# A change to a kernel

A Trainium2 kernel in raw Bass. Each change is traced through the code before it is run; then its result is given, and at the end why.

## The inputs

From the reference program:

~~~python
kernel_name = 'mk_adj_seq_d1_adj_r2_9c2efb'
~~~

The reference program's inputs, by name, type and shape:

~~~text
x: float32 [128, 64, 128]
adj: float32 [128, 64, 64]
L0_gnn_We1: float32 [256, 128]
L0_gnn_be1: float32 [128]
L0_gnn_ge: float32 [128]
L0_gnn_bge: float32 [128]
L0_gnn_We2: float32 [128, 128]
L0_gnn_be2: float32 [128]
L0_gnn_Wn1: float32 [256, 128]
L0_gnn_bn1: float32 [128]
L0_gnn_gn: float32 [128]
L0_gnn_bgn: float32 [128]
L0_gnn_Wn2: float32 [128, 128]
L0_gnn_bn2: float32 [128]
~~~

## The kernel

This version passes the check below. Parts that the changes do not touch are left out, as marked.

~~~python
from contextlib import ExitStack
import numpy as np
import concourse.bass as bass
from concourse import mybir
F32 = mybir.dt.float32
F32R = mybir.dt.float32r
I32 = mybir.dt.int32
ALU = mybir.AluOpType
ACT = mybir.ActivationFunctionType
AXX = mybir.AxisListType.X
B, N, D = 128, 64, 128
PAIRS = B // 2
QUADS = PAIRS // 2
EPS = 1e-5
UNITS = 16
TILES = 8
K_B, K_A, K_S = 0, 64, 96
K_ROWS = 114
SLOT = 32
GS = 132
RUNS = ((0, 3), (3, 6), (6, 8), (8, 11), (11, 14), (14, 16))
RUN_LAG = 1
U_RING = 3
Z_RING = 8
X_RING = 4
NEWTON_C = (0.5 ** (1 / 3), 1.0, 2.0)
R_SCALE = 16.0
RSQRT_MAGIC = 0x5F3759DF - 2 ** 23 / 3
XT, XA, XB, XN, XW = 0, 128, 256, 384, 512
XCOLS = 576
W_A, W_B, BE1_R, GE_R, BGE_R, BE1_C = 0, 128, 256, 384, 512, 640
W1_COLS = 641
WN_A, WN_B, WE2T, BE2_BC, BN1_R, BN2_R, WN2, GN_C, BGN_C = 0, 128, 256, 384, 512, 640, 768, 896, 897
W2_COLS = 898
C_ID, C_MASK, C_ONES, C_ROWS = 0, 128, 384, 512
CONST_COLS = 528
class Quad:
    def __init__(self, c):
        self.c = c
    def __add__(self, d):
        return Quad(self.c + d)
    def __sub__(self, d):
        return Quad(self.c - d)
    def exists(self):
        return 0 <= self.c < QUADS
    def ring(self, n):
        return self.c % n
    def count(self, each=1):
        return (self.c + 1) * each
    def slot_count(self, n, each=16):
        return (self.c // n + 1) * each
    def unit(self, u):
        return self.c * UNITS + u
    def unit_count(self, u):
        return self.unit(u) + 1
    def run_count(self, r):
        return self.c * len(RUNS) + r + 1
def schedule(iteration):
    for c in range(QUADS + 2):
        iteration(Quad(c))
def build(nc, xw, w1_in, w2_in, const_in, select_in, out):
    ctx = ExitStack()
    with ctx:
        def sb(name, shape, dt=F32):
            return ctx.enter_context(nc.sbuf_tensor(name, shape, dt))
        def pb(name, shape):
            return ctx.enter_context(nc.psum_tensor(name, shape, F32))
        def sem(name):
            return ctx.enter_context(nc.semaphore(name))
        def dram(name, shape):
            return nc.dram_tensor(name, shape, F32, kind="Internal").ap()
# ... lines 72 to 75 left out
        w2 = sb("w2", [128, W2_COLS])
        const = sb("const", [128, CONST_COLS])
        select = sb("select", [128, 16 * N])
        ident = const[:, C_ID:C_ID + 128]
# ... lines 80 to 82 left out
        rowmask = const[:, C_ROWS:C_ROWS + 16].rearrange("q (m t) -> q m t", m=4)
        be1_r, ge_r, bge_r = (w1[:, o:o + D] for o in (BE1_R, GE_R, BGE_R))
        bn1_r, bn2_r = (w2[:, o:o + D] for o in (BN1_R, BN2_R))
        wn1 = w2[:, WN_A:WN_A + 2 * D].rearrange("q (m f) -> q m f", m=2)
        mean = sb("mean", [128, 6])
        w1c = sb("w1c", [128, 2, D])
        w_ab = sb("w_ab", [128, 2, D])
        w_h = sb("w_h", [128, D])
        be1c_col = sb("be1c_col", [128, 1])
        be1c_r = sb("be1c_r", [128, D])
        bge_s = sb("bge_s", [128, D])
        bias_hl = sb("bias_hl", [128, 4, D], F32R)
        gconst = sb("gconst", [128, 4, D])
# ... lines 96 to 98 left out
        eps = sb("eps", [128, 2])
        minus_half = sb("minus_half", [128, 2])
        newton_c = sb("newton_c", [128, 3])
        warm = sb("warm", [128, 2])
        xin = sb("xin", [128, X_RING, 2, XCOLS])
        ab = sb("ab", [128, 2, 2, D])
        ab_hl = sb("ab_hl", [128, 2, 2, 2, D], F32R)
        abT = sb("abT", [128, 2, 256])
        sq = sb("sq", [128, 2, 256])
        ve = sb("ve", [128, 2, N])
        y = sb("y", [128, 2, N])
        nt = sb("nt", [128, 2, 2, N])
        std = sb("std", [128, 2, N])
# ... lines 112 to 138 left out
        w1_loaded, w2_loaded = sem("w1_loaded"), sem("w2_loaded")
        const_loaded, select_loaded = sem("const_loaded"), sem("select_loaded")
        x_in = [sem(f"x_in{n}") for n in range(X_RING)]
# ... lines 142 to 146 left out
        centred, gmov_const, lsta_const = sem("centred"), sem("gmov_const"), sem("lsta_const")
        gconst_done = sem("gconst_done")
        fold_in, fold_full, fold_done = sem("fold_in"), sem("fold_full"), sem("fold_done")
        pool_const, ones_done = sem("pool_const"), sem("ones_done")
        abT_full, abT_done, sq_done = sem("abT_full"), sem("abT_done"), sem("sq_done")
        ab_full, ab_done, hi_done, lo_done = sem("ab_full"), sem("ab_done"), sem("hi_done"), sem("lo_done")
        v_full, ve_done, y_done = sem("v_full"), sem("ve_done"), sem("y_done")
        r_done, std_done, s_hi_done, s_done = sem("r_done"), sem("std_done"), sem("s_hi_done"), sem("s_done")
        rT_full, rT_done = sem("rT_full"), sem("rT_done")
        wsel_done, xb_done, vb_done = sem("wsel_done"), sem("xb_done"), sem("vb_done")
        u_full, z_done, g_done, sum_done = sem("u_full"), sem("z_done"), sem("g_done"), sem("sum_done")
        ms_done = [sem(f"ms_done{n}") for n in range(2)]
        mT_full, mT_done = sem("mT_full"), sem("mT_done")
        h_full, h_read, stats_done, mv_done = sem("h_full"), sem("h_read"), sem("stats_done"), sem("mv_done")
        rstd_done, n1_done, n1T_full, g2_done = sem("rstd_done"), sem("n1_done"), sem("n1T_full"), sem("g2_done")
        y_full, out_done = sem("y_full"), sem("out_done")
# ... lines 163 to 167 left out
        def _(sp):
            def load_x(k):
                if k.c >= X_RING:
                    sp.wait_ge(h_full, (k - X_RING).count())
                    sp.wait_ge(xb_done, (k - X_RING).count())
                sp.dma_start(xin[:, k.ring(X_RING)].rearrange("q a c -> q (a c)"), xw[k.c]).then_inc(x_in[k.ring(X_RING)], 16)
            def store_products(k):
                sp.wait_ge(lo_done, k.count())
                sp.dma_start(store_ab[k.c].rearrange("a m l q f -> q (a m l) f"),
                             ab_hl[:].bitcast(F32).rearrange("q a m l f -> q (a m l) f")).then_inc(ab_stored, 16)
            def load_g(k, pair):
                if k.c >= 1:
                    sp.wait_ge(z_done, (k - 1).unit_count(8 * pair + 7))
                if pair == 0:
                    sp.wait_ge(ab_stored, k.count(16))
                gv = gmov[pair][:].bitcast(F32)
                src = store_ab[k.c][pair, 1].rearrange("l (jl ph) f -> (l jl) ph f", ph=4)
                sp.dma_start(gv[K_B:K_A].rearrange("q ph (t f) -> q ph t f", t=4),
                             src.unsqueeze(2).to_broadcast([64, 4, 4, D])).then_inc(g_in[pair], 16)
                src = store_ab[k.c][pair, 0].rearrange("l (r p) f -> (l r) (p f)", p=8)
                sp.dma_start(gv[K_A:K_S].rearrange("q (h par) x -> q h (par x)", h=2),
                             src.unsqueeze(1).to_broadcast([32, 2, 8 * D])).then_inc(g_in[pair], 16)
            def store_std(k):
                sp.wait_ge(s_done, k.count())
                sp.dma_start(store_s[k.c].rearrange("a c q j -> q (a c) j"),
                             s_hl[:].bitcast(F32).rearrange("q a c j -> q (a c) j")).then_inc(s_stored, 16)
            def load_s(k, pair):
                if pair == 0:
                    sp.wait_ge(s_stored, k.count(16))
                lv = lsta[pair][:].bitcast(F32)
                sv = store_s[k.c][pair].rearrange("c (par i) j -> c par (i j)", par=2)
                for par in range(2):
                    sp.dma_start(lv[K_S:K_S + 16, par],
                                 sv[:, par].rearrange("c (tl x) -> c tl x", tl=4)).then_inc(l_in[pair], 16)
            def store_rT(k):
                sp.wait_ge(rT_done, k.count())
                sp.dma_start(store_r[k.c].rearrange("p q e -> q p e"), rT[:]).then_inc(r_stored, 16)
            def load_r(k):
                sp.wait_ge(r_stored, k.count(16))
                sp.dma_start(rwa[k.ring(2)][:].rearrange("q s e -> q (s e)"),
                             store_r[k.c].rearrange("p (jl s) e -> (p jl) (s e)", s=4)).then_inc(r_in[k.ring(2)], 16)
            def store_out(k):
                sp.wait_ge(out_done, k.count())
                sp.dma_start(out_v[k.c], outs[:, k.ring(2)]).then_inc(out_stored[k.ring(2)], 16)
            sp.dma_start(w1[:], w1_in).then_inc(w1_loaded, 16)
            load_x(Quad(0))
            sp.dma_start(const[:], const_in).then_inc(const_loaded, 16)
            sp.dma_start(select[:], select_in).then_inc(select_loaded, 16)
            load_x(Quad(1))
            sp.dma_start(w2[:], w2_in).then_inc(w2_loaded, 16)
            store_products(Quad(0))
            load_g(Quad(0), 0)
# ... lines 220 to 226 left out
            def iteration(k):
                if k.exists():
                    load_g(k, 1)
                    load_s(k, 1)
                if (k - 2).exists():
                    store_out(k - 2)
                if (k + 1).exists():
                    store_std(k + 1)
                    store_rT(k + 1)
                    load_r(k + 1)
                    load_g(k + 1, 0)
                    load_s(k + 1, 0)
                if (k + 3).exists():
                    load_x(k + 3)
                if (k + 2).exists():
                    store_products(k + 2)
            schedule(iteration)
            for n in range(2):
                sp.wait_ge(out_stored[n], QUADS // 2 * 16)
        @block.gpsimd
        def _(pool):
            def squares(k):
                pool.wait_ge(abT_done, k.count())
                if (k - 1).exists():
                    pool.wait_ge(v_full, (k - 1).count())
                nc.gpsimd.tensor_tensor(sq[:], abT[:], abT[:], ALU.mult).then_inc(sq_done, 1)
            def split(k):
                pool.wait_ge(ab_done, k.count())
                if (k - 1).exists():
                    pool.wait_ge(ab_stored, (k - 1).count(16))
                nc.gpsimd.tensor_copy(ab_hl[:, :, :, 0], ab[:]).then_inc(hi_done, 1)
                pool.wait_ge(hi_done, k.count())
                nc.gpsimd.tensor_tensor(ab_hl[:, :, :, 1], ab[:], ab_hl[:, :, :, 0].bitcast(F32),
                                        ALU.subtract).then_inc(lo_done, 1)
            def newton(k):
                pool.wait_ge(y_done, k.count())
                done = 0
                def step(ins):
                    nonlocal done
                    done += 1
                    ins.then_inc(newton_step, 1)
                    pool.wait_ge(newton_step, (k - 2).count(11) + done)
                for n in range(3):
                    step(nc.gpsimd.tensor_tensor(nt[:, 0], y[:], y[:], ALU.mult))
                    step(nc.gpsimd.tensor_tensor(nt[:, 1], nt[:, 0], ve[:], ALU.mult))
                    step(nc.gpsimd.tensor_tensor(nt[:, 0], newton_c[:, n:n + 1].unsqueeze(2).to_broadcast([128, 2, N]), nt[:, 1],
                                                 ALU.subtract))
                    if n < 2:
                        step(nc.gpsimd.tensor_tensor(y[:], y[:], nt[:, 0], ALU.mult))
                pool.wait_ge(rT_full, (k - 1).count())
                nc.gpsimd.tensor_tensor(r[:].rearrange("q jl a h -> q a jl h"),
                                        y[:].rearrange("q a (jl h) -> q a jl h", h=2),
                                        nt[:, 0].rearrange("q a (jl h) -> q a jl h", h=2), ALU.mult).then_inc(r_done, 1)
            def deviations(k):
                pool.wait_ge(r_done, k.count())
                if (k - 1).exists():
                    pool.wait_ge(s_stored, (k - 1).count(16))
                v = ve[:].rearrange("q a (jl h) -> q a jl h", h=2)
                rv = r[:].rearrange("q jl a h -> q a jl h")
# ... lines 286 to 301 left out
            def node_bias(k):
                pool.wait_ge(ms_done[1], k.count())
                if (k - 1).exists():
                    pool.wait_ge(h_read, (k - 1).count())
                nc.gpsimd.tensor_tensor(vb[:], v_r[:].unsqueeze(1).to_broadcast([128, 2, D]),
                                        ms[:, :, D:D + 1].to_broadcast([128, 2, D]), ALU.mult).then_inc(pool_vb, 1)
                pool.wait_ge(pool_vb, k.count())
                nc.gpsimd.tensor_tensor(vb[:], vb[:], bn1_r.unsqueeze(1).to_broadcast([128, 2, D]),
                                        ALU.add).then_inc(vb_done, 1)
            def residual(k):
                if (k - 2).exists():
                    pool.wait_ge(out_done, (k - 2).count())
                nc.gpsimd.tensor_tensor(xb[:, k.ring(2)], xin[:, k.ring(X_RING), :, XN:XN + D],
                                        bn2_r.unsqueeze(1).to_broadcast([128, 2, D]), ALU.add).then_inc(xb_done, 1)
            def normalise(k):
                pool.wait_ge(mv_done, k.count())
                nc.gpsimd.tensor_tensor(vpe[:], mv[:, :, 1], eps[:], ALU.add).then_inc(pool_rstd, 1)
                pool.wait_ge(pool_rstd, k.count())
                nc.gpsimd.tensor_tensor(rstd[:], vpe[:], minus_half[:], ALU.pow).then_inc(rstd_done, 1)
                pool.wait_ge(rstd_done, k.count())
                if (k - 1).exists():
                    pool.wait_ge(n1T_full, (k - 1).count())
                nc.gpsimd.tensor_tensor(n1[:], hpre[:], rstd[:].unsqueeze(2).to_broadcast([128, 2, D]),
                                        ALU.mult).then_inc(n1_done, 1)
            nc.gpsimd.memset(wsel[0][:], 0.0).then_inc(pool_const, 1)
            nc.gpsimd.memset(eps[:], EPS).then_inc(pool_const, 1)
            nc.gpsimd.memset(minus_half[:], -0.5).then_inc(pool_const, 1)
            for n, c in enumerate(NEWTON_C):
                nc.gpsimd.memset(newton_c[:, n:n + 1], 3 * c * c).then_inc(pool_const, 1)
            nc.gpsimd.memset(g[:, :, :, D:D + 1], 1.0).then_inc(ones_done, 1)
            squares(Quad(0))
            pool.wait_ge(pool_const, 6)
            pool.wait_ge(const_loaded, 16)
            split(Quad(0))
            squares(Quad(1))
            select_weights(Quad(0))
            deviations(Quad(0))
            split(Quad(1))
            nc.gpsimd.memset(wsel[1][:], 0.0).then_inc(pool_const, 1)
            pool.wait_ge(pool_const, 7)
            pool.wait_ge(w2_loaded, 16)
            def iteration(k):
                if (k + 1).exists():
                    newton(k + 1)
                    deviations(k + 1)
                    select_weights(k + 1)
                if (k - 1).exists():
                    if k.c == 1:
                        pool.wait_ge(fold_done, 1)
                    node_bias(k - 1)
                if (k + 2).exists():
                    squares(k + 2)
                if (k - 1).exists():
                    residual(k - 1)
                    normalise(k - 1)
                if (k + 2).exists():
                    split(k + 2)
            schedule(iteration)
        @block.scalar
        def _(act):
            def copy_abT(k):
                act.wait_ge(abT_full, k.count())
                if (k - 1).exists():
                    act.wait_ge(v_full, (k - 1).count())
                    act.wait_ge(sq_done, (k - 1).count())
                nc.scalar.activation(abT[:, 0], p[:, 0:256], ACT.Identity, bias=be1c_col[:])
                nc.scalar.copy(abT[:, 1], p[:, 256:512]).then_inc(abT_done, 1)
            def copy_ab(k, src):
                act.wait_ge(ab_full, k.count())
                if (k - 1).exists():
                    act.wait_ge(lo_done, (k - 1).count())
                nc.scalar.copy(ab[:].rearrange("q a m f -> q (a m f)"), src).then_inc(ab_done, 1)
            def copy_rT(k):
                act.wait_ge(rT_full, k.count())
                if (k - 1).exists():
                    act.wait_ge(r_stored, (k - 1).count(16))
                src = (p[:, 256:384] if k.c else first_r).rearrange("q (pt tq p) -> q p tq pt", pt=8, tq=4)
                nc.scalar.copy(rT[:].rearrange("q p (tq pt) -> q p tq pt", tq=4), src).then_inc(rT_done, 1)
            def copy_messages(k, pair):
                act.wait_ge(sum_done, k.run_count(3 * pair + 2))
                if (k - 1).exists():
                    act.wait_ge(mT_full, (k - 1).count())
                    act.wait_ge(vb_done, (k - 1).count())
                nc.scalar.copy(ms[:, pair, 0:D + 1], msg[:, 0:D + 1]).then_inc(ms_done[pair], 1)
            def copy_mT(k):
                act.wait_ge(mT_full, k.count())
                if (k - 1).exists():
                    act.wait_ge(h_full, (k - 1).count())
                nc.scalar.copy(mT[:].rearrange("q a f -> q (a f)"), p[:, 0:256]).then_inc(mT_done, 1)
            def node_gelu(k):
                act.wait_ge(n1T_full, k.count())
                if (k - 1).exists():
                    act.wait_ge(y_full, (k - 1).count())
                nc.scalar.activation(g2T[:].rearrange("q a f -> q (a f)"), p[:, 0:256], ACT.Gelu,
                                     bias=w2[:, BGN_C:BGN_C + 1], scale=w2[:, GN_C:GN_C + 1]).then_inc(g2_done, 1)
            def edge_gelu(k, u):
                act.wait_ge(z_done, k.unit_count(u))
                slot = u % Z_RING
                nc.scalar.activation(g[:, slot, :, 0:D], z[:, slot], ACT.Gelu).then_inc(g_done, 1)
            def lsta_constants(n):
                nc.scalar.copy(lsta[n][:], select[:].unsqueeze(1).to_broadcast([128, 2, 16 * N])).then_inc(lsta_const, 1)
            def gmov_constants(n):
                nc.scalar.copy(gmov[n][K_S:128], gconst[K_S:128].rearrange("q t f -> q (t f)").unsqueeze(1)
                               .to_broadcast([32, 4, 4 * D])).then_inc(gmov_const, 1)
            act.wait_ge(pool_const, 6)
            nc.scalar.activation(warm[:], eps[:], ACT.Gelu)
            act.wait_ge(select_loaded, 16)
            lsta_constants(0)
            act.wait_ge(centred, 1)
            copy_abT(Quad(0))
            copy_ab(Quad(0), first_ab[0])
# ... lines 413 to 415 left out
            copy_rT(Quad(0))
            act.wait_ge(gconst_done, 1)
            for n in range(2):
                gmov_constants(n)
            act.wait_ge(w2_loaded, 16)
            def iteration(k):
                for u in range(UNITS):
                    if k.exists():
                        if u == 0 and k.c == 0:
                            act.wait_ge(ones_done, 1)
                        edge_gelu(k, u)
                    if u == 1 and (k - 1).exists():
                        copy_messages(k - 1, 1)
                    if u == 3 and (k + 2).exists():
                        copy_abT(k + 2)
                    if u == 5:
                        if (k + 1).exists():
                            act.wait_ge(rT_full, (k + 1).count())
                        if (k - 1).exists():
                            copy_mT(k - 1)
                        if (k + 1).exists():
                            copy_rT(k + 1)
                    if u == 10 and k.exists():
                        copy_messages(k, 0)
                    if u == 11 and (k + 2).exists():
                        copy_ab(k + 2, p[:])
                    if u == 13 and (k - 1).exists():
                        node_gelu(k - 1)
            schedule(iteration)
        @block.vector
        def _(dve):
            steps = [0]
            def link(ins):
                steps[0] += 1
                ins.then_inc(dve_step, 1)
                dve.wait_ge(dve_step, steps[0])
            def variance(k):
                dve.wait_ge(v_full, k.count())
                if (k - 1).exists():
                    dve.wait_ge(s_done, (k - 1).count())
                nc.vector.tensor_scalar(ve[:].rearrange("q a j -> q (a j)"), p[:, 256:256 + 2 * N] if k.c else first_v, 0.0, EPS,
                                        ALU.max, ALU.add).then_inc(ve_done, 1)
            def first_guess(k):
                dve.wait_ge(ve_done, k.count())
                nc.vector.tensor_scalar(y[:].bitcast(I32), ve[:].bitcast(I32), -0.5, float(RSQRT_MAGIC), ALU.mult,
                                        ALU.add).then_inc(y_done, 1)
            def first_newton():
                dve.wait_ge(y_done, 1)
                for n, c in enumerate(NEWTON_C):
                    link(nc.vector.scalar_tensor_tensor(out=nt[:, 0], in0=y[:], scalar=-1.0, in1=y[:],
                                                        op0=ALU.mult, op1=ALU.mult))
                    link(nc.vector.tensor_tensor(nt[:, 1], nt[:, 0], ve[:], ALU.mult))
                    if n < 2:
                        link(nc.vector.scalar_tensor_tensor(out=y[:], in0=nt[:, 1], scalar=3 * c * c, in1=y[:],
                                                            op0=ALU.add, op1=ALU.mult))
                    else:
                        for a in range(2):
                            last = nc.vector.scalar_tensor_tensor(
                                out=r[:, :, a],
                                in0=nt[:, 1, a].rearrange("q (jl h) -> q jl h", h=2), scalar=3 * c * c,
                                in1=y[:, a].rearrange("q (jl h) -> q jl h", h=2), op0=ALU.add, op1=ALU.mult)
                        last.then_inc(r_done, 1)
            def node_sum(k):
                dve.wait_ge(h_full, k.count())
                dve.wait_ge(vb_done, k.count())
                if (k - 1).exists():
                    dve.wait_ge(n1_done, (k - 1).count())
                nc.vector.tensor_tensor(hpre[:].rearrange("q a f -> q (a f)"), p[:, 0:256],
                                        vb[:].rearrange("q a f -> q (a f)"), ALU.add).then_inc(h_read, 1)
            def node_stats(k):
                dve.wait_ge(h_read, k.count())
                nc.vector.bn_stats(stats[:, 0], hpre[:, 0])
                nc.vector.bn_stats(stats[:, 1], hpre[:, 1]).then_inc(stats_done, 1)
            def node_mean(k):
                nc.vector.bn_aggr(mv[:, 0], stats[:, 0])
                nc.vector.bn_aggr(mv[:, 1], stats[:, 1]).then_inc(mv_done, 1)
            def finish(k):
                dve.wait_ge(y_full, k.count())
                dve.wait_ge(xb_done, k.count())
                if (k - 2).exists():
                    dve.wait_ge(out_stored[k.ring(2)], (k - 2).slot_count(2))
                nc.vector.tensor_tensor(outs[:, k.ring(2)].rearrange("q a f -> q (a f)"), p[:, 0:256],
                                        xb[:, k.ring(2)].rearrange("q a f -> q (a f)"), ALU.add).then_inc(out_done, 1)
            def scale(k, u):
                dve.wait_ge(u_full, k.unit_count(u))
                if u == 0:
                    dve.wait_ge(r_in[k.ring(2)], k.slot_count(2))
                s, tq = divmod(u, 4)
                rv = rwa[k.ring(2)][:, s, TILES * tq:TILES * (tq + 1)]
                nc.vector.tensor_tensor(z[:, u % Z_RING], up[k.unit(u) % U_RING][:],
                                        rv.unsqueeze(2).to_broadcast([128, TILES, D]), ALU.mult).then_inc(z_done, 1)
            dve.wait_ge(w1_loaded, 16)
            w1v = w1[:, W_A:W_A + 2 * D].rearrange("q (m f) -> q m f", m=2)
            nc.vector.reduce_sum(mean[:, 0:2], w1v, axis=AXX)
            link(nc.vector.reduce_sum(mean[:, 2:3], be1_r, axis=AXX))
            link(nc.vector.tensor_scalar(mean[:, 0:3], mean[:, 0:3], 1.0 / D, None, ALU.mult))
            nc.vector.tensor_scalar(be1c_col[:], w1[:, BE1_C:BE1_C + 1], mean[:, 2:3], None, ALU.subtract)
            nc.vector.tensor_scalar(w1c[:, 0], w1v[:, 0], mean[:, 0:1], None, ALU.subtract)
            link(nc.vector.tensor_scalar(w1c[:, 1], w1v[:, 1], mean[:, 1:2], 1.0 / 64, ALU.subtract, ALU.mult))
            nc.vector.scalar_tensor_tensor(out=w_ab[:, 0], in0=w1c[:, 0], scalar=1 / R_SCALE, in1=ge_r,
                                           op0=ALU.mult, op1=ALU.mult)
            nc.vector.scalar_tensor_tensor(out=w_ab[:, 1], in0=w1c[:, 1], scalar=64 / R_SCALE, in1=ge_r,
                                           op0=ALU.mult, op1=ALU.mult).then_inc(centred, 1)
            nc.vector.tensor_scalar(bge_s[:], bge_r, 1 / R_SCALE ** 2, None, ALU.mult)
            link(nc.vector.tensor_scalar(be1c_r[:], be1_r, mean[:, 2:3], None, ALU.subtract))
            link(nc.vector.scalar_tensor_tensor(out=be1c_r[:], in0=be1c_r[:], scalar=1 / R_SCALE, in1=ge_r,
                                                op0=ALU.mult, op1=ALU.mult))
            sources = ((0, bge_s[:]), (2, be1c_r[:]))
            for m, src in sources:
# ... lines 525 to 528 left out
            link(last)
            dve.wait_ge(const_loaded, 16)
            q = slice(K_S, 128)
            bias = [bias_hl[q, m].bitcast(F32) for m in range(4)]
# ... lines 533 to 539 left out
            for tl in range(4):
                last = nc.vector.scalar_tensor_tensor(out=gconst[q, tl], in0=bias[1], scalar=rowmask[q, 1, tl:tl + 1],
                                                      in1=gconst[q, tl], op0=ALU.mult, op1=ALU.add)
            last.then_inc(gconst_done, 1)
            variance(Quad(0))
            first_guess(Quad(0))
            first_newton()
            variance(Quad(1))
            first_guess(Quad(1))
            dve.wait_ge(w2_loaded, 16)
            nc.vector.reduce_sum(mean[:, 3:5], wn1, axis=AXX)
            link(nc.vector.reduce_sum(mean[:, 5:6], bn1_r, axis=AXX))
            link(nc.vector.tensor_scalar(mean[:, 3:6], mean[:, 3:6], 1.0 / D, None, ALU.mult))
            nc.vector.tensor_scalar(w_h[:], wn1[:, 0], mean[:, 3:4], None, ALU.subtract)
            nc.vector.tensor_scalar(bn1_r, bn1_r, mean[:, 5:6], None, ALU.subtract)
            nc.vector.tensor_scalar(wn1[:, 1], wn1[:, 1], mean[:, 4:5], None, ALU.subtract).then_inc(fold_in, 1)
            def iteration(k):
                for u in range(UNITS):
                    if k.exists():
                        scale(k, u)
                    if u == 0 and k.c == 0:
                        dve.wait_ge(fold_full, 1)
                        nc.vector.tensor_copy(wc[:], p[:, 0:D])
                        nc.vector.tensor_copy(v_r[:], p[:, D:2 * D]).then_inc(fold_done, 1)
                    if u == 2 and (k - 2).exists():
                        finish(k - 2)
                    if u == 10:
                        if (k + 2).exists():
                            dve.wait_ge(v_full, (k + 2).count())
                        if (k - 1).exists():
                            node_sum(k - 1)
                        if (k + 2).exists():
                            variance(k + 2)
                    if u == 11:
                        if (k - 1).exists():
                            node_stats(k - 1)
                        if (k + 2).exists():
                            first_guess(k + 2)
                        if (k - 1).exists():
                            dve.wait_ge(stats_done, (k - 1).count())
                            node_mean(k - 1)
            schedule(iteration)
        @block.tensor
        def _(pe):
            def feature_products(k):
                pe.wait_ge(x_in[k.ring(X_RING)], k.slot_count(X_RING))
                xT = xin[:, k.ring(X_RING), :, XT:XT + 128]
                nc.tensor.matmul(p[:, 0:256], w1c[:, 0], xT, start=True, stop=True)
                nc.tensor.matmul(p[:, 256:512], w1c[:, 1], xT, start=True, stop=True).then_inc(abT_full, 1)
            def node_products(k, dst):
                for a in range(2):
                    nc.tensor.matmul(dst[:, 256 * a:256 * a + D], xin[:, k.ring(X_RING), a, XA:XA + 128], w_ab[:, 0],
                                     start=True, stop=True)
                    last = nc.tensor.matmul(dst[:, 256 * a + D:256 * a + 2 * D], xin[:, k.ring(X_RING), a, XB:XB + 128],
                                            w_ab[:, 1], start=True, stop=True)
                last.then_inc(ab_full, 1)
            def variances(k, dst):
                pe.wait_ge(sq_done, k.count())
                for a in range(2):
                    for t in range(3):
                        for par in range(2):
                            s = slice(128 * a + 64 * par, 128 * a + 64 * par + 64)
                            left, right = ((abT[:, 0, s], abT[:, 1, s]), (sq[:, 0, s], ones_a), (ones_b, sq[:, 1, s]))[t]
                            last = nc.tensor.matmul(dst[64 * par:64 * par + 64, N * a:N * a + N], left, right,
                                                    start=(t == 0), stop=(t == 2))
                last.then_inc(v_full, 1)
            def transpose_r(k, dst):
                pe.wait_ge(r_done, k.count())
                nc.tensor.transpose(dst, r[:].rearrange("q jl a h -> q (jl a h)"), ident).then_inc(rT_full, 1)
            def u_product(k, u):
                pair = u // 8
                if u % 8 == 0:
                    pe.wait_ge(g_in[pair], k.count(32))
                    pe.wait_ge(l_in[pair], k.count(32))
                n = k.unit(u)
                if n >= U_RING:
                    pe.wait_ge(z_done, k.unit_count(u - U_RING))
                h, tq = divmod(u % 8, 4)
                for par in range(2):
                    selector = lsta[pair][0:K_ROWS, par, 256 * tq:256 * tq + 256].rearrange("q (e h) -> q h e", h=2)
                    last = nc.tensor.matmul(up[n % U_RING][:, 4 * par:4 * par + 4, :].rearrange("q t f -> q (t f)"),
                                            selector[:, h], gmov[pair][0:K_ROWS, 2 * h + par, :],
                                            start=True, stop=True)
                last.then_inc(u_full, 1)
# ... lines 624 to 642 left out
            def transpose_messages(k):
                for a in range(2):
                    pe.wait_ge(ms_done[a], k.count())
                for a in range(2):
                    last = nc.tensor.transpose(p[:, 128 * a:128 * a + 128], ms[:, a, 0:D], ident)
                last.then_inc(mT_full, 1)
            def node_hidden(k):
                pe.wait_ge(mT_done, k.count())
                for a in range(2):
                    o = p[:, 128 * a:128 * a + 128]
                    nc.tensor.matmul(o, mT[:, a], wc[:], start=True, stop=False)
                    last = nc.tensor.matmul(o, xin[:, k.ring(X_RING), a, XT:XT + 128], w_h[:], start=False, stop=True)
                last.then_inc(h_full, 1)
            def transpose_n1(k):
                pe.wait_ge(n1_done, k.count())
                for a in range(2):
                    last = nc.tensor.transpose(p[:, 128 * a:128 * a + 128], n1[:, a], ident)
                last.then_inc(n1T_full, 1)
            def node_output(k):
                pe.wait_ge(g2_done, k.count())
                for a in range(2):
                    last = nc.tensor.matmul(p[:, 128 * a:128 * a + 128], g2T[:, a], w2[:, WN2:WN2 + D],
                                            start=True, stop=True)
                last.then_inc(y_full, 1)
            pe.wait_ge(centred, 1)
            feature_products(Quad(0))
            node_products(Quad(0), first_ab[0])
            pe.wait_ge(abT_done, 1)
            feature_products(Quad(1))
            pe.wait_ge(const_loaded, 16)
            variances(Quad(0), first_v)
            node_products(Quad(1), first_ab[1])
            transpose_r(Quad(0), first_r)
            pe.wait_ge(abT_done, 2)
            variances(Quad(1), p[:, 256:384])
            pe.wait_ge(gmov_const, 2)
            def iteration(k):
                nxt, two, prev, old = (k + 1).exists(), (k + 2).exists(), k - 1, k - 2
                for run, (first, end) in enumerate(RUNS):
                    for u in range(first, end):
                        if k.exists():
                            if k.unit(u) == 1:
                                pe.wait_ge(ab_done, 2)
                            if k.unit(u) == 2:
                                pe.wait_ge(rT_done, 1)
                            u_product(k, u)
                    if run == 0 and k.c == 0:
                        pe.wait_ge(w2_loaded, 16)
                        pe.wait_ge(fold_in, 1)
                        pe.wait_ge(ve_done, 2)
                        nc.tensor.matmul(p[:, 0:D], w2[:, WE2T:WE2T + D], wn1[:, 1], start=True, stop=True)
                        nc.tensor.matmul(p[:, D:2 * D], w2[:, BE2_BC:BE2_BC + D], wn1[:, 1], start=True,
                                         stop=True).then_inc(fold_full, 1)
                    if run == 0 and old.exists():
                        node_output(old)
                    if run == 1 and two:
                        if old.exists():
                            pe.wait_ge(out_done, old.count())
                        elif k.c == 0:
                            pe.wait_ge(fold_done, 1)
                        else:
                            pe.wait_ge(ab_done, (k + 1).count())
                        feature_products(k + 2)
                    if run == 2:
                        if two:
                            pe.wait_ge(abT_done, (k + 2).count())
                        elif old.exists():
                            pe.wait_ge(out_done, old.count())
                        if prev.exists():
                            transpose_messages(prev)
                        if nxt:
                            transpose_r(k + 1, p[:, 256:384])
                    if run == 3:
                        if prev.exists():
                            pe.wait_ge(mT_done, prev.count())
                        if nxt:
                            pe.wait_ge(rT_done, (k + 1).count())
                        if prev.exists():
                            node_hidden(prev)
                        if two:
                            variances(k + 2, p[:, 256:384])
                    if run == 4 and two:
                        if prev.exists():
                            pe.wait_ge(h_read, prev.count())
                        pe.wait_ge(ve_done, (k + 2).count())
                        node_products(k + 2, p)
                    if run == 5 and prev.exists():
                        if two:
                            pe.wait_ge(ab_done, (k + 2).count())
                        transpose_n1(prev)
                    of, run_of = (k, run - RUN_LAG) if run >= RUN_LAG else (prev, run - RUN_LAG + len(RUNS))
                    if of.exists():
                        weighted_sum(of, run_of)
            schedule(iteration)
_WEIGHTS = ['We1', 'be1', 'ge', 'bge', 'We2', 'be2', 'Wn1', 'bn1', 'gn', 'bgn', 'Wn2', 'bn2']
# ... lines 738 to 740 left out
    p, jl = np.divmod(np.arange(128), 32)
# ... lines 742 to 760 left out
def kernel(x, adj, **weights):
# ... lines 762 to 771 left out
    def rows(v):
        return np.broadcast_to(v[None, :], (128, D))
    def col(v):
        return v[:, None]
    w1 = np.concatenate([w["We1"][:D], w["We1"][D:], rows(w["be1"]), rows(w["ge"]), rows(w["bge"]), col(w["be1"])], axis=1)
    w2 = np.concatenate([w["Wn1"][:D], w["Wn1"][D:], w["We2"].T, np.broadcast_to(col(w["be2"]), (128, D)), rows(w["bn1"]),
                         rows(w["bn2"]), w["Wn2"], col(w["gn"]), col(w["bgn"])], axis=1)
# ... lines 779 to 782 left out
    for name, a in given.items():
        a = np.ascontiguousarray(a)
        arrays[f"in_{name}"] = a
        args.append(nc.dram_tensor(f"in_{name}", a.shape, mybir.dt.from_np(a.dtype), kind="ExternalInput").ap())
    args.append(nc.dram_tensor("out_x", (B, N, D), F32, kind="ExternalOutput").ap())
# ... lines 788 to 791 left out
~~~

## The check

Each version is built for the chip and then run in the instruction-level simulator with its race detector on. The run must end, and the outputs must be finite and agree with the reference within bounds. A version can fail by a data race, a semaphore race, a deadlock, NaN or inf, wrong values, a read of memory that it has not written, or a refusal by the build. The simulator fills memory that was never written with NaN and refuses most reads of bytes that still belong to an earlier tile.

## Change 1, to the kernel above

~~~diff
--- before.py
+++ after.py
@@ -86,7 +86,7 @@
         wn1 = w2[:, WN_A:WN_A + 2 * D].rearrange("q (m f) -> q m f", m=2)
         mean = sb("mean", [128, 6])
         w1c = sb("w1c", [128, 2, D])
-        w_ab = sb("w_ab", [128, 2, D])
+        ge_s = sb("ge_s", [128, 2, D])
         w_h = sb("w_h", [128, D])
         be1c_col = sb("be1c_col", [128, 1])
         be1c_r = sb("be1c_r", [128, D])
@@ -102,6 +102,7 @@
         warm = sb("warm", [128, 2])
         xin = sb("xin", [128, X_RING, 2, XCOLS])
         ab = sb("ab", [128, 2, 2, D])
+        ab_s = sb("ab_s", [128, 2, 2, D])
         ab_hl = sb("ab_hl", [128, 2, 2, 2, D], F32R)
         abT = sb("abT", [128, 2, 256])
         sq = sb("sq", [128, 2, 256])
@@ -150,6 +151,7 @@
         pool_const, ones_done = sem("pool_const"), sem("ones_done")
         abT_full, abT_done, sq_done = sem("abT_full"), sem("abT_done"), sem("sq_done")
         ab_full, ab_done, hi_done, lo_done = sem("ab_full"), sem("ab_done"), sem("hi_done"), sem("lo_done")
+        ab_scaled = sem("ab_scaled")
         v_full, ve_done, y_done = sem("v_full"), sem("ve_done"), sem("y_done")
         r_done, std_done, s_hi_done, s_done = sem("r_done"), sem("std_done"), sem("s_hi_done"), sem("s_done")
         rT_full, rT_done = sem("rT_full"), sem("rT_done")
@@ -231,11 +233,11 @@
                 if (k - 2).exists():
                     store_out(k - 2)
                 if (k + 1).exists():
+                    load_g(k + 1, 0)
                     store_std(k + 1)
+                    load_s(k + 1, 0)
                     store_rT(k + 1)
                     load_r(k + 1)
-                    load_g(k + 1, 0)
-                    load_s(k + 1, 0)
                 if (k + 3).exists():
                     load_x(k + 3)
                 if (k + 2).exists():
@@ -254,9 +256,12 @@
                 pool.wait_ge(ab_done, k.count())
                 if (k - 1).exists():
                     pool.wait_ge(ab_stored, (k - 1).count(16))
-                nc.gpsimd.tensor_copy(ab_hl[:, :, :, 0], ab[:]).then_inc(hi_done, 1)
+                nc.gpsimd.tensor_tensor(ab_s[:], ab[:], ge_s[:].unsqueeze(1).to_broadcast([128, 2, 2, D]),
+                                        ALU.mult).then_inc(ab_scaled, 1)
+                pool.wait_ge(ab_scaled, k.count())
+                nc.gpsimd.tensor_copy(ab_hl[:, :, :, 0], ab_s[:]).then_inc(hi_done, 1)
                 pool.wait_ge(hi_done, k.count())
-                nc.gpsimd.tensor_tensor(ab_hl[:, :, :, 1], ab[:], ab_hl[:, :, :, 0].bitcast(F32),
+                nc.gpsimd.tensor_tensor(ab_hl[:, :, :, 1], ab_s[:], ab_hl[:, :, :, 0].bitcast(F32),
                                         ALU.subtract).then_inc(lo_done, 1)
             def newton(k):
                 pool.wait_ge(y_done, k.count())
@@ -349,13 +354,13 @@
                     if k.c == 1:
                         pool.wait_ge(fold_done, 1)
                     node_bias(k - 1)
+                    residual(k - 1)
+                if (k + 2).exists():
+                    split(k + 2)
+                if (k - 1).exists():
+                    normalise(k - 1)
                 if (k + 2).exists():
                     squares(k + 2)
-                if (k - 1).exists():
-                    residual(k - 1)
-                    normalise(k - 1)
-                if (k + 2).exists():
-                    split(k + 2)
             schedule(iteration)
         @block.scalar
         def _(act):
@@ -364,15 +369,26 @@
                 if (k - 1).exists():
                     act.wait_ge(v_full, (k - 1).count())
                     act.wait_ge(sq_done, (k - 1).count())
-                nc.scalar.activation(abT[:, 0], p[:, 0:256], ACT.Identity, bias=be1c_col[:])
-                nc.scalar.copy(abT[:, 1], p[:, 256:512]).then_inc(abT_done, 1)
+                left, right = p[:, 0:256], p[:, 256:512]
+                if k.c >= 2:
+                    left = left.rearrange("q (a r p) -> q a p r", a=2, r=16)
+                    right = right.rearrange("q (ap h jl) -> q ap jl h", ap=4, h=2)
+                    dst = (abT[:, 0].rearrange("q (a p r) -> q a p r", a=2, p=8),
+                           abT[:, 1].rearrange("q (ap jl h) -> q ap jl h", ap=4, h=2))
+                else:
+                    dst = abT[:, 0], abT[:, 1]
+                nc.scalar.activation(dst[0], left, ACT.Identity, bias=be1c_col[:])
+                nc.scalar.copy(dst[1], right).then_inc(abT_done, 1)
             def copy_ab(k, src):
                 act.wait_ge(ab_full, k.count())
                 if (k - 1).exists():
                     act.wait_ge(lo_done, (k - 1).count())
+                    act.wait_ge(abT_full, (k - 1).count())
                 nc.scalar.copy(ab[:].rearrange("q a m f -> q (a m f)"), src).then_inc(ab_done, 1)
             def copy_rT(k):
                 act.wait_ge(rT_full, k.count())
+                if (k - 2).exists():
+                    act.wait_ge(h_read, (k - 2).count())
                 if (k - 1).exists():
                     act.wait_ge(r_stored, (k - 1).count(16))
                 src = (p[:, 256:384] if k.c else first_r).rearrange("q (pt tq p) -> q p tq pt", pt=8, tq=4)
@@ -427,18 +443,15 @@
                     if u == 1 and (k - 1).exists():
                         copy_messages(k - 1, 1)
                     if u == 3 and (k + 2).exists():
-                        copy_abT(k + 2)
-                    if u == 5:
-                        if (k + 1).exists():
-                            act.wait_ge(rT_full, (k + 1).count())
-                        if (k - 1).exists():
-                            copy_mT(k - 1)
-                        if (k + 1).exists():
-                            copy_rT(k + 1)
+                        copy_ab(k + 2, p[:])
+                    if u == 5 and (k - 1).exists():
+                        copy_mT(k - 1)
+                    if u == 9 and (k + 1).exists():
+                        copy_rT(k + 1)
                     if u == 10 and k.exists():
                         copy_messages(k, 0)
                     if u == 11 and (k + 2).exists():
-                        copy_ab(k + 2, p[:])
+                        copy_abT(k + 2)
                     if u == 13 and (k - 1).exists():
                         node_gelu(k - 1)
             schedule(iteration)
@@ -512,10 +525,8 @@
             nc.vector.tensor_scalar(be1c_col[:], w1[:, BE1_C:BE1_C + 1], mean[:, 2:3], None, ALU.subtract)
             nc.vector.tensor_scalar(w1c[:, 0], w1v[:, 0], mean[:, 0:1], None, ALU.subtract)
             link(nc.vector.tensor_scalar(w1c[:, 1], w1v[:, 1], mean[:, 1:2], 1.0 / 64, ALU.subtract, ALU.mult))
-            nc.vector.scalar_tensor_tensor(out=w_ab[:, 0], in0=w1c[:, 0], scalar=1 / R_SCALE, in1=ge_r,
-                                           op0=ALU.mult, op1=ALU.mult)
-            nc.vector.scalar_tensor_tensor(out=w_ab[:, 1], in0=w1c[:, 1], scalar=64 / R_SCALE, in1=ge_r,
-                                           op0=ALU.mult, op1=ALU.mult).then_inc(centred, 1)
+            nc.vector.tensor_scalar(ge_s[:, 0], ge_r, 1 / R_SCALE, None, ALU.mult)
+            nc.vector.tensor_scalar(ge_s[:, 1], ge_r, 64 / R_SCALE, None, ALU.mult).then_inc(centred, 1)
             nc.vector.tensor_scalar(bge_s[:], bge_r, 1 / R_SCALE ** 2, None, ALU.mult)
             link(nc.vector.tensor_scalar(be1c_r[:], be1_r, mean[:, 2:3], None, ALU.subtract))
             link(nc.vector.scalar_tensor_tensor(out=be1c_r[:], in0=be1c_r[:], scalar=1 / R_SCALE, in1=ge_r,
@@ -544,8 +555,6 @@
             variance(Quad(0))
             first_guess(Quad(0))
             first_newton()
-            variance(Quad(1))
-            first_guess(Quad(1))
             dve.wait_ge(w2_loaded, 16)
             nc.vector.reduce_sum(mean[:, 3:5], wn1, axis=AXX)
             link(nc.vector.reduce_sum(mean[:, 5:6], bn1_r, axis=AXX))
@@ -558,26 +567,29 @@
                     if k.exists():
                         scale(k, u)
                     if u == 0 and k.c == 0:
+                        dve.wait_ge(v_full, 2)
                         dve.wait_ge(fold_full, 1)
                         nc.vector.tensor_copy(wc[:], p[:, 0:D])
                         nc.vector.tensor_copy(v_r[:], p[:, D:2 * D]).then_inc(fold_done, 1)
-                    if u == 2 and (k - 2).exists():
-                        finish(k - 2)
-                    if u == 10:
-                        if (k + 2).exists():
-                            dve.wait_ge(v_full, (k + 2).count())
+                    if u == 2:
+                        if (k + 1).exists():
+                            dve.wait_ge(v_full, (k + 1).count())
+                        if (k - 2).exists():
+                            finish(k - 2)
+                        if (k + 1).exists():
+                            variance(k + 1)
+                    if u == 3 and (k + 1).exists():
+                        first_guess(k + 1)
+                    if u == 9:
+                        if (k + 1).exists():
+                            dve.wait_ge(rT_full, (k + 1).count())
                         if (k - 1).exists():
                             node_sum(k - 1)
-                        if (k + 2).exists():
-                            variance(k + 2)
-                    if u == 11:
-                        if (k - 1).exists():
-                            node_stats(k - 1)
-                        if (k + 2).exists():
-                            first_guess(k + 2)
-                        if (k - 1).exists():
-                            dve.wait_ge(stats_done, (k - 1).count())
-                            node_mean(k - 1)
+                    if u == 10 and (k - 1).exists():
+                        node_stats(k - 1)
+                    if u == 11 and (k - 1).exists():
+                        dve.wait_ge(stats_done, (k - 1).count())
+                        node_mean(k - 1)
             schedule(iteration)
         @block.tensor
         def _(pe):
@@ -587,12 +599,19 @@
                 nc.tensor.matmul(p[:, 0:256], w1c[:, 0], xT, start=True, stop=True)
                 nc.tensor.matmul(p[:, 256:512], w1c[:, 1], xT, start=True, stop=True).then_inc(abT_full, 1)
             def node_products(k, dst):
+                pe.wait_ge(x_in[k.ring(X_RING)], k.slot_count(X_RING))
                 for a in range(2):
-                    nc.tensor.matmul(dst[:, 256 * a:256 * a + D], xin[:, k.ring(X_RING), a, XA:XA + 128], w_ab[:, 0],
+                    nc.tensor.matmul(dst[:, 256 * a:256 * a + D], xin[:, k.ring(X_RING), a, XA:XA + 128], w1c[:, 0],
                                      start=True, stop=True)
                     last = nc.tensor.matmul(dst[:, 256 * a + D:256 * a + 2 * D], xin[:, k.ring(X_RING), a, XB:XB + 128],
-                                            w_ab[:, 1], start=True, stop=True)
+                                            w1c[:, 1], start=True, stop=True)
                 last.then_inc(ab_full, 1)
+            def transpose_products(k):
+                pe.wait_ge(ab_done, k.count())
+                for m in range(2):
+                    for a in range(2):
+                        last = nc.tensor.transpose(p[:, 256 * m + 128 * a:256 * m + 128 * a + 128], ab[:, a, m], ident)
+                last.then_inc(abT_full, 1)
             def variances(k, dst):
                 pe.wait_ge(sq_done, k.count())
                 for a in range(2):
@@ -673,8 +692,6 @@
             variances(Quad(0), first_v)
             node_products(Quad(1), first_ab[1])
             transpose_r(Quad(0), first_r)
-            pe.wait_ge(abT_done, 2)
-            variances(Quad(1), p[:, 256:384])
             pe.wait_ge(gmov_const, 2)
             def iteration(k):
                 nxt, two, prev, old = (k + 1).exists(), (k + 2).exists(), k - 1, k - 2
@@ -686,49 +703,54 @@
                             if k.unit(u) == 2:
                                 pe.wait_ge(rT_done, 1)
                             u_product(k, u)
-                    if run == 0 and k.c == 0:
-                        pe.wait_ge(w2_loaded, 16)
-                        pe.wait_ge(fold_in, 1)
-                        pe.wait_ge(ve_done, 2)
-                        nc.tensor.matmul(p[:, 0:D], w2[:, WE2T:WE2T + D], wn1[:, 1], start=True, stop=True)
-                        nc.tensor.matmul(p[:, D:2 * D], w2[:, BE2_BC:BE2_BC + D], wn1[:, 1], start=True,
-                                         stop=True).then_inc(fold_full, 1)
-                    if run == 0 and old.exists():
-                        node_output(old)
+                    if run == 0:
+                        if k.c == 0:
+                            pe.wait_ge(w2_loaded, 16)
+                            pe.wait_ge(fold_in, 1)
+                            pe.wait_ge(abT_done, 2)
+                            nc.tensor.matmul(p[:, 0:D], w2[:, WE2T:WE2T + D], wn1[:, 1], start=True, stop=True)
+                            nc.tensor.matmul(p[:, D:2 * D], w2[:, BE2_BC:BE2_BC + D], wn1[:, 1], start=True,
+                                             stop=True).then_inc(fold_full, 1)
+                        elif k.c == 1:
+                            pe.wait_ge(abT_done, (k + 1).count())
+                        if old.exists():
+                            node_output(old)
+                        if nxt:
+                            variances(k + 1, p[:, 256:384])
                     if run == 1 and two:
                         if old.exists():
                             pe.wait_ge(out_done, old.count())
                         elif k.c == 0:
                             pe.wait_ge(fold_done, 1)
+                        pe.wait_ge(ve_done, (k + 1).count())
+                        node_products(k + 2, p)
+                    if run == 2 and prev.exists():
+                        if two:
+                            pe.wait_ge(ab_done, (k + 2).count())
                         else:
-                            pe.wait_ge(ab_done, (k + 1).count())
-                        feature_products(k + 2)
-                    if run == 2:
-                        if two:
-                            pe.wait_ge(abT_done, (k + 2).count())
-                        elif old.exists():
-                            pe.wait_ge(out_done, old.count())
-                        if prev.exists():
-                            transpose_messages(prev)
-                        if nxt:
-                            transpose_r(k + 1, p[:, 256:384])
+                            if nxt:
+                                pe.wait_ge(ve_done, (k + 1).count())
+                            if old.exists():
+                                pe.wait_ge(out_done, old.count())
+                        transpose_messages(prev)
                     if run == 3:
                         if prev.exists():
                             pe.wait_ge(mT_done, prev.count())
+                            node_hidden(prev)
+                        elif two:
+                            pe.wait_ge(ab_done, (k + 2).count())
                         if nxt:
-                            pe.wait_ge(rT_done, (k + 1).count())
-                        if prev.exists():
-                            node_hidden(prev)
-                        if two:
-                            variances(k + 2, p[:, 256:384])
+                            transpose_r(k + 1, p[:, 256:384])
                     if run == 4 and two:
                         if prev.exists():
                             pe.wait_ge(h_read, prev.count())
-                        pe.wait_ge(ve_done, (k + 2).count())
-                        node_products(k + 2, p)
+                        pe.wait_ge(rT_done, (k + 1).count())
+                        transpose_products(k + 2)
                     if run == 5 and prev.exists():
                         if two:
-                            pe.wait_ge(ab_done, (k + 2).count())
+                            pe.wait_ge(abT_done, (k + 2).count())
+                        elif nxt:
+                            pe.wait_ge(rT_done, (k + 1).count())
                         transpose_n1(prev)
                     of, run_of = (k, run - RUN_LAG) if run >= RUN_LAG else (prev, run - RUN_LAG + len(RUNS))
                     if of.exists():
~~~

### Trace

1. Hunks in order.
 - `w_ab` becomes `ge_s` (same shape). `ab_s` adds 2 KiB per partition, and the semaphore `ab_scaled` is new.
 - SP: `load_g(k + 1, 0)` and `load_s(k + 1, 0)` move ahead of the rT store.
 - Pool: `split` scales `ab` into `ab_s` first. `residual` and `split` move earlier, and `squares` moves last.
 - ACT: `copy_abT` reorders columns for `k.c >= 2`. `copy_ab` gains a wait on `abT_full`, and `copy_rT` a wait on `h_read`. `copy_ab` is now at u=3, `copy_rT` at 9, `copy_abT` at 11.
 - DVE: writes `ge_s`. `variance(k+1)` is at u=2, `first_guess(k+1)` at 3, `node_sum` at 9, the statistics at 10 and 11.
 - PE: `node_products` uses `w1c`. `transpose_products` replaces `feature_products` for quads 2 onward. The waits on bank `p` are rearranged.
 The bodies of `select_weights`, `deviations`, `weighted_sum`, the constants and the host packing are left out or partly so.

2. Does the new name `ge_s` have a writer before its first read? DVE writes both halves and the second carries `.then_inc(centred, 1)`. PE waits `centred` before the products. Pool reads `ge_s` after `ab_done`, which follows those products. The scale is unchanged: 1/16 for m=0 and 64/16 for m=1, with `w1c[:, 1]` already divided by 64. The operands are SBUF, legal for GpSimd.

3. Is `ab_s` overwritten too early? `split(k)` waits `ab_stored` for k-1. That store waits `lo_done`, which the last reader of `ab_s` increments. Within one split, `ab_scaled` and `hi_done` order the three Pool instructions. `ab` itself has two readers, Pool and `transpose_products`; `copy_ab` waits `lo_done` and `abT_full` of k-1, covering both.

4. Bank `p`, trip k=0. PE waits `abT_done` 2, runs the fold matmuls, then `variances(Quad(1))`. DVE waits `v_full` 2 and `fold_full` before the fold copies, so no PE write overlaps them. PE waits `fold_done` 1 and `ve_done` 2 before `node_products(2)`. ACT copies at `ab_full` 3; PE waits `ab_done` 3 in run 3 before `transpose_r(1)`, then `rT_done` 2 in run 4 before `transpose_products(2)`. Ordered.

5. Trip k=1: run 0 waits `abT_done` 3 before `variances(2)`. For a middle k, `node_output(k-2)` waits `g2_done`, whose gelu is at ACT u=13 of the preceding trip, after `copy_abT` at u=11. DVE waits `v_full` of k+1 before `finish` and `variance`. Run 1 waits `out_done` and `ve_done`, run 2 `ab_done`, run 3 `mT_done`. DVE then waits `rT_full` before `node_sum`, and `copy_rT(k+1)` waits `h_read` of k-1, so the two readers do not meet. Run 4 waits `h_read` and `rT_done`; run 5 waits `abT_done`. The Trainium skill's PSUM page calls for guarding by bank and quadrant, and these waits guard the whole bank.

6. Last trips, with QUADS=32. At k=30 run 2 waits `ve_done` 32 and `out_done`, and run 5 waits `rT_done`. At k=31 `out_done` precedes `transpose_messages`, and `n1_done` implies `h_read`. Nothing open appears.

7. Is there a cycle? ACT u=9 waits `h_read(k-1)`, which DVE gives after `rT_full(k+1)` and `vb_done(k-1)`. PE run 3 gives the former after `r_done(k+1)`; Pool gives `r_done` and later `vb_done`, starting from `y_done` at DVE u=3. No printed line in that chain needs `rT_done(k+1)`. The hidden `select_weights` lies on it and is not guessed at. On SP, `load_g(k+1, 0)` needs unit 7 of k only, and `ab_stored(k+1)` comes from the preceding trip. The moved `load_s` still follows that `z_done` wait, so overwriting `lsta[0]` is safe.

8. Column order of the transposed products, left side. After `transpose_products`, column 128a+q of the m=0 half is row q of `ab[:, a, 0]`. `load_g` reads those rows as `"l (r p) f -> (l r) (p f)", p=8`, so q = 8r + p, where p is the tile. `copy_rT` splits the i order of `abT` as `(pt tq p)`, that is i = 16·tile + r. The new `"q (a r p) -> q a p r"`, written to `(a p r)`, agrees.

9. Right side. `load_g` reads `store_ab[k.c][pair, 1]` as `"l (jl ph) f -> (l jl) ph f", ph=4`, so q = 4·jl + ph. `u_product` picks block `2 * h + par`, giving q = 4·jl + 2h + par. The order wanted in `abT[:, 1]` is that of `variances`: slices at `128 * a + 64 * par`, with j = 2·jl + h from `"q a (jl h) -> q a jl h"`.

10. The new line is `right.rearrange("q (ap h jl) -> q ap jl h", ap=4, h=2)`, which takes q as 64·par + 32·h + jl. Try q=1: by step 9 it is jl=0, h=0, par=1, due at destination 64. The new line reads par=0, h=0, jl=1 and writes destination 2. Every odd q below 64 belongs to batch 1 yet lands in batch 0's half.

11. Could the hidden host packing rescue this? No host line changes. The DRAM path still needs q mod 4 = 2h+par, since `gmov` block 2h+par serves the tiles of `par`. `select` can permute rows within a block but cannot move a row between blocks. `store_products` keeps q as the partition. The two readings therefore cannot both hold.

12. Consequence: from quad 2 on, `abT[:, 1]` holds B columns of wrong nodes, half of them from the other graph. `variances` forms its cross term and B squares from those, so `r` and the deviations belong to other pairs, while the products in `gmov` stay right. `ALU.max` with 0 and `EPS` keeps the variance positive, so results stay finite. Quads 0 and 1 use `feature_products` and remain right.

13. Weighing: bank ordering, buffer reuse and progress close on printed waits. The order mismatch is certain on every schedule and reaches thirty of thirty-two quads, with errors far above rounding. The forecast is finite but wrong outputs.

Verdict before the run: it gives wrong values (chance of passing: 12 in 100).

### Result

The version passed the check.

## Why change 1 passed

A near version failed with a data race:

~~~text
RaceCondition: Single-core race (core 0)
READ(xin) without proper synchronization with prior op WRITE(xin) that updates x_in2 to 16, but this READ only waited on x_in2 >= 0. The prior op is SDMA packets on HWDGE queue of SP (qSPDynamicHW) engines 0,1,2,3,4,5,6,7,8,9,10,11,12,13,14,15 (#14 on engine 0).
Prior Instruction I-73 :  SP DMACopy out=[dt.float32@xin_set+2304:[[4608, 128], [1, 1152]]] in=[dt.float32@in_xw_set+294912:[[1152, 128], [1, 1152]]] queue=qSPDynamicHW mode=Copy oob_is_err=True cce_op=AluOpType.bypass single_packet=False ant_dge_precooked=True  update:S[x_in2]+=16
[cut]
~~~

From that version to this one:

~~~diff
--- before.py
+++ after.py
@@ -600,4 +600,5 @@
                 nc.tensor.matmul(p[:, 256:512], w1c[:, 1], xT, start=True, stop=True).then_inc(abT_full, 1)
             def node_products(k, dst):
+                pe.wait_ge(x_in[k.ring(X_RING)], k.slot_count(X_RING))
                 for a in range(2):
                     nc.tensor.matmul(dst[:, 256 * a:256 * a + D], xin[:, k.ring(X_RING), a, XA:XA + 128], w1c[:, 0],
~~~

The place the runs pin is the load of `xin`. In the kernel before the change `feature_products(k + 2)` opens with `pe.wait_ge(x_in[k.ring(X_RING)], k.slot_count(X_RING))`. It runs on PE before `node_products(k + 2, p)`, so that one wait covers both reads. The change drops `feature_products` for quads 2 onward, and the wait goes with it.

The near version differs only by that line in `node_products`. Its message names the write: SP's DMA into `xin_set+2304`, which is slot 2 at 1152 columns a slot, from `in_xw_set+294912`, which is quad 2. It updates `x_in2` to 16, while the read waited for `x_in2 >= 0`. The reading instruction is cut from the message; it is likely the first product of quad 2. With the line back, PE waits for `(2 // 4 + 1) * 16 = 16`. The rule comes from the message and from the skill's DMA page: only the full 16 means that the data has landed.

The later reads of quad 2's slot in `node_hidden` and `residual` depend on these products. Slot reuse still waits on `h_full` and `xb_done`.

Whether the column order of `copy_abT` agrees, or a mismatch stays within the check's bounds, is not pinned by either run.

On a chip. No chip run of this version is shown, and a pass in the simulator leaves that open.

The trace in hindsight. The forecast was wrong. Steps 10 to 12 set `"q (ap h jl) -> q ap jl h"` against `"l (jl ph) f -> (l jl) ph f"` and predicted wrong values, and step 13 called the mismatch certain. The pass contradicts that forecast. The printed lines still read as two different orders, and no run shows which assumption fails: the agreement of the layouts, or the size of the effect. Step 13's "errors far above rounding" was assumed without working out an error or having the check's bound.

No step visited the removed `x_in` wait. Step 1 reduced the hunk to "`transpose_products` replaces `feature_products`", and steps 4 and 5 followed bank `p` alone. Listing the waits of the removed call would have shown that `node_products` now needs its own, and the added line supplies it. Step 13's "buffer reuse" did not cover the first arrival of the data.

To carry over. When a change removes the first reader of a DMA-loaded slot on an engine, check that the next reader there takes over its wait for the slot's full count. A suspected layout mismatch needs an error estimate before it is called certain to fail a bounded check.
